# A change to a kernel

A Trainium2 kernel in raw Bass. Each change is traced through the code before it is run; then its result is given, and at the end why.

## The inputs

From the reference program:

~~~python
kernel_name = 'mk_decoder_preln_d1_seqx_r4_0ad0e3'
~~~

The reference program's inputs, by name, type and shape:

~~~text
x: float32 [8, 512, 256]
ctx_512: float32 [8, 512, 128]
L0_attn_W_qkv: float32 [768, 256]
L0_attn_b_qkv: float32 [768]
L0_attn_W_out: float32 [256, 256]
L0_attn_b_out: float32 [256]
L0_xattn_Wk: float32 [256, 256]
L0_xattn_bk: float32 [256]
L0_xattn_Wq: float32 [256, 256]
L0_xattn_bq: float32 [256]
L0_xattn_Wv: float32 [256, 256]
L0_xattn_bv: float32 [256]
L0_xattn_Wck: float32 [128, 256]
L0_xattn_bck: float32 [256]
L0_xattn_Wcq: float32 [256, 256]
L0_xattn_bcq: float32 [256]
L0_xattn_Wcv: float32 [128, 256]
L0_xattn_bcv: float32 [256]
L0_xattn_Wp: float32 [256, 256]
L0_xattn_bp: float32 [256]
L0_ffn_Wg: float32 [256, 16]
L0_ffn_w1: float32 [16, 256, 1024]
L0_ffn_w2: float32 [16, 1024, 256]
~~~

## The kernel

This version passes the check below. Parts that the changes do not touch are left out, as marked.

~~~python
from contextlib import ExitStack
import numpy as np
import concourse.bass as bass
from concourse import mybir
F32 = mybir.dt.float32
F16 = mybir.dt.float16
BF16 = mybir.dt.bfloat16
U32 = mybir.dt.uint32
ALU = mybir.AluOpType
ACT = mybir.ActivationFunctionType
AX_X = mybir.AxisListType.X
P = 128
NB, T, D, DC = 8, 512, 256, 128
H, HD = 16, 16
TT = T // P
FT = D // P
GH = 4
NG = H // GH
SLOTS = NG * TT * 2
S_UNITS = H * TT
RING_S = RING_K = 3
LEAD = 12
E, CAP, F = 16, NB * T // 16, 1024
FF = F // P
PART = 64
STACK = 3 * HD
MROWS = STACK + 2
PAIRS = H // 2
S_BANKS = ((1, 2), (0, 1), (2, 0)) * 10 + ((1, 2), (1, 0))
WSCALE = 16.0
MSCALE = 1024.0
SM_SCALE = HD ** -0.5
P_RING = 4
FILL_SLOTS = (17, 18, 22, 25, 30, 31)
PACKED = 16 * 2 * FT
FOLD_SLOT = 8
NEGMAX_SLOTS = {"negmax1": (5,), "negmax2": (13,), "negmax3": (21,), "negmax0": (29,)}
SLOTS_OF = {
    "first": {"xT0": (6,), "xT1": (7,), "proj0": (9,), "proj1": (11,), "proj2": (13,), "proj3": (15,),
              "ln": (2, 3, 4, 5), "lower": (14, 16, 18, 20), "store": (16, 18, 20, 22)},
    "second": {"v0": (2,), "v1": (4,), "xT0": (6,), "xT1": (7,), "proj0": (9,), "proj1": (11,), "proj2": (13,), "proj3": (15,),
               "ln": (2, 3, 4, 5), "lower": (14, 16, 30, 31), "store": (16, 30, 31, 31)},
    "AA": {"v0": (1,), "v1": (3,), "xT0": (7,), "xT1": (9,), "proj0": (11,), "proj1": (15,), "proj2": (19,),
           "proj3": (23,), "out0": (25,), "out1": (27,), "ln": (1, 3, 4, 6), "load": (2, 3, 6, 7, 8, 9, 10, 11),
           "split": (8, 10), "lower": (18, 22, 26, 30), "store": (20, 23, 30, 31), "recip": 7, "norm": 13, "attn": 15, "bias": 1},
    "AB": {"v0": (1,), "v1": (3,), "xT0": (7,), "xT1": (9,), "proj0": (15,), "proj1": (17,), "proj2": (19,), "proj3": (23,),
           "out0": (25,), "out1": (31,), "ln": (2, 3, 5, 6), "load": (1, 2, 3, 5, 6, 8, 9, 10),
           "split": (8, 10, 16, 18, 20, 24), "store": (18, 20, 22, 26), "recip": 5, "norm": 12, "attn": 20, "bias": 1},
    "AC": {"v0": (1,), "v1": (3,), "ctxT0": (7,), "proj0": (9,), "proj1": (11,), "proj2": (15,), "proj3": (17,),
           "out0": (23,), "out1": (31,), "load": (1, 3, 3, 6, 7, 9, 9, 10), "split": (8, 10, 12, 16, 18),
           "store": (12, 14, 18, 20), "recip": 8, "norm": 13, "attn": 15, "bias": 0},
    "BB": {"v0": (1,), "v1": (3,), "xT0": (9,), "xT1": (11,), "proj0": (15,), "proj1": (17,), "zT0": (15,), "zT1": (17,),
           "proj2": (19,), "logits0": (19,), "proj3": (23,), "count0": (23,), "out0": (25,), "out1": (27,),
           "ln": (2, 5, 6, 7), "load": (1, 2, 3, 6, 7, 8, 9, 10), "split": (10, 12, 16, 18, 20, 24), "store": (18, 20, 22, 26),
           "recip": 7, "norm": 11, "attn": 16, "route": (10, 11, 12, 13), "chain": (14, 19, 20, 23, 24),
           "scatter": (27, 27, 28, 28, 29, 30, 31, 31), "back": 13, "out": 17},
    "CC": {"v0": (1,), "v1": (3,), "ctxT0": (7,), "proj0": (9,), "proj1": (11,), "proj2": (15,), "proj3": (17,),
           "zT0": (19,), "zT1": (20,), "logits0": (23,), "out0": (24,), "count0": (27,), "out1": (28,),
           "load": (1, 2, 3, 6, 7, 8, 9, 10), "split": (8, 10, 12, 16, 18), "store": (12, 14, 18, 20), "recip": 8, "norm": 11,
           "attn": 20, "bias": 2, "route": (6, 9, 13, 15), "chain": (23, 25, 26, 28, 28), "exp": 24,
           "scatter": (29, 29, 30, 30, 30, 31, 31, 31), "back": 16, "out": 15},
    "end": {"out0": (8,), "out1": (9,), "zT0": (19,), "zT1": (20,), "logits0": (22,), "count0": (25,), "recip": 5, "norm": 6,
            "attn": 7, "route": (12, 13, 14, 15), "chain": (22, 23, 23, 25, 25), "scatter": (28, 28, 28, 28, 28, 28, 28, 28),
            "back": 15, "out": 14},
}
NO_ROW = 65536
NEG = -1e30
LN_EPS = 1e-5
def q_from(kind, kt):
    return kt * P if kind == "B" else 0
class Body:
    def __init__(self, kind, prev, nxt, nx2, n, dn=0, route=False):
        self.kind, self.prev, self.nxt, self.nx2, self.route = kind, prev, nxt, nx2, route
        self.parity = n % 2
        self.fin = prev if prev in ("A", "C") else None
        self.form = "first" if n == -2 else "second" if n == -1 else "end" if kind is None else "A" + nx2 if kind == "A" else kind + kind
        self.slots = SLOTS_OF[self.form]
        self.attn_slot, self.recip_slot, self.norm_slot = (self.slots.get(k) for k in ("attn", "recip", "norm"))
        self.scatter_slots, self.route_steps, self.chain_slots = (self.slots.get(k, ()) for k in ("scatter", "route", "chain"))
        self.ln_steps, self.load_slots = self.slots.get("ln", ()), self.slots.get("load", ())
        self.warm_rows = {16: 3} if kind == "B" else {0: 3}
        self.n, self.dn, self.ahead = n, dn, None
        self.base, self.stride, self.i = {}, {}, 0
    def at(self, sem, k=0):
        return self.base[sem] + self.i * self.stride.get(sem, 0) + k if self.stride.get(sem, 0) \
            else self.base[sem] + k
    def routed(self):
        return self.batch(-1 if self.kind is None else -2)
    def batch(self, ahead=0):
        n = self.n + ahead
        if n < NB:
            return n + self.dn * self.i if self.dn else n
        b = (n - NB) // 2
        return b + (self.dn // 2) * self.i if self.dn else b
    def counts(self):
        c, run, prep, had = {}, self.kind is not None, self.nxt, self.prev is not None
        c["scores_q"] = c["max_done"] = (2 * (SLOTS - LEAD) if run else 0) + (2 * LEAD if prep else 0)
        groups = (3 if run else 0) + (1 if prep else 0)
        c["negmax_hi"] = c["negmax_rows"] = groups
        c["negmax_in_0"] = 32 * ((1 if run else 0) + (1 if prep else 0))
        c["negmax_in_1"] = 64 if run else 0
        c["scores_k"] = c["exp_done"] = 2 * SLOTS if run else 0
        c["av_done"] = self.av_count(SLOTS - 1)
        c["av_out"] = (3 if run else 0) + (1 if had else 0)
        c["packed_0"] = PACKED * 2 if run else 0
        c["packed_1"] = (PACKED if run else 0) + (PACKED if had else 0)
        c["recip_done"] = c["attn_mul"] = int(had)
        c["attn_hi"] = c["attn_out"] = FT if self.n == 24 else int(self.fin is not None)
        c["recip_stored"] = 16 * int(had)
        c["recip_in"] = 16 * FT * int(had)
        c["attn_sum"] = FT if self.n == 24 else int(self.prev == "C")
        c["jobs_done"] = len(self.jobs())
        ln = int(self.nx2 in ("A", "B"))
        rt = int(self.route)
        c["bn_done"] = c["ln_var"] = c["ln_rstd"] = c["ln_out"] = ln + rt
        c["ln_step"] = 3 * (ln + rt)
        c["x_bias"] = int(self.kind == "A") + int(self.nx2 == "B")
        c["xT_out"] = c["xT_lo"] = 2 * ln
        c["ctx_in"] = 16 * int(self.nx2 == "C")
        c["ctxT_out"] = c["ctxT_lo"] = int(self.nx2 == "C")
        rope = 4 * int(self.nx2 == "A")
        for s in ("rope_in", "rope_cos", "rope_sin", "rope_out"):
            c[s] = rope
        c["swap_in_0"] = c["swap_in_1"] = 16 * rope if self.n >= 0 else 0
        for j in range(4):
            c[f"first_swap_{j}"] = 32 if self.n < 0 else 0
            c[f"first_stored_{j}"] = 32 if self.n == -2 else 0
        c["hi_out"] = c["lo_out"] = 4 if self.nx2 else 0
        c["staged"] = {"A": 2, "B": 6, "C": 5, None: 0}[self.nx2] if self.n >= 0 else 0
        c["parts_stored"] = 128 if self.nx2 and self.n > -2 else 0
        c["stack_in"] = 16 * len(LOADS) if prep else 0
        c["v_out"] = 2 if prep else 0
        c["x_out"] = 2 if self.fin else 0
        c["zT_out"] = 2 * rt
        c["route_dve"] = ROUTE_STEPS * rt
        c["route_exp"] = c["onehot_out"] = c["index_out"] = c["gate_set"] = rt
        c["scattered"] = c["back_scattered"] = 16 * TT * rt
        c["back_set"] = rt
        c["x_stored"] = 16 * rt
        return c
    def av(self, t):
        kind = self.kind if t >= 3 else self.prev
        if not kind or t % 2 == 0:
            return None
        unit = (t - 3) % SLOTS
        return t < 3, unit, q_from(kind, unit % 8 // 2)
    def av_count(self, t):
        return sum(self.av(i) is not None for i in range(t + 1))
    def jobs(self):
        slots = {**NEGMAX_SLOTS, **self.slots}
        names = []
        if self.nxt:
            names += ["v0", "v1", "negmax0"]
        if self.kind:
            names += ["negmax1", "negmax2", "negmax3"]
        if self.nx2 in ("A", "B"):
            names += ["xT0", "xT1"]
        if self.nx2 == "C":
            names += ["ctxT0"]
        if self.nx2:
            names += ["proj0", "proj1", "proj2", "proj3"]
        if self.fin:
            names += ["out0", "out1"]
        if self.route:
            names += ["zT0", "zT1", "logits0", "count0"]
        return sorted((slots[name][-1], name[:-1], int(name[-1]), slots[name][0]) for name in names)
    def bias_slot(self, which):
        return self.ln_steps[3] + 1 if which else self.slots["bias"]
    def staged(self, name, j):
        return {"xT": j + 1, "ctxT": 1, "proj": j + 1 + (2 if self.nx2 == "B" else 1)}[name]
    def freed(self, idx):
        if idx < 0 and self.n < 0:
            return ("jobs_done" if self.n == -2 else "rope_in"), 0
        if idx < 0:
            return self.before.freed(len(self.before.jobs()) - 1)[0], 0
        _, name, j, _ = self.jobs()[idx]
        if name == "proj" and self.n < 0:
            return "rope_in", 1
        if name == "proj" and self.nx2 == "A":
            return "rope_in", j + 1
        if self.n >= 0 and name in ("xT", "ctxT", "proj"):
            return "staged", self.staged(name, j)
        if name == "negmax":
            return "negmax_rows", (j if j else 4) if self.kind else 1
        return {"xT": ("xT_lo", j + 1), "ctxT": ("ctxT_lo", 1), "zT": ("zT_out", j + 1), "v": ("v_out", j + 1),
                "out": ("x_out", j + 1), "logits": ("route_dve", 2),
                "count": ("route_dve", 12)}[name]
ROUTE_STEPS = 18
LOADS = [(qk, hh, rows, kept) for qk, halves in ((0, ((0, 0, 1), (1, 0, 2))), (1, ((0, 0, 2), (2, 1, 1))))
         for rows, kept in ((half[0], half[1:]) for half in halves) for hh in range(2)]
def plan():
    blocks = [
        (1, [Body(None, None, None, "A", -2)]),
        (1, [Body(None, None, "A", "A", -1)]),
        (1, [Body("A", None, "A", "A", 0)]),
        (1, [Body("A", "A", "A", "A", n) for n in range(1, 6)]),
        (1, [Body("A", "A", "A", "B", 6)]),
        (1, [Body("A", "A", "B", "C", 7)]),
        (1, [Body("B", "A", "C", "B", 8)]),
        (1, [Body("C", "B", "B", "C", 9)]),
        (1, [b for n in range(10, 22, 2) for b in (Body("B", "C", "C", "B", n), Body("C", "B", "B", "C", n + 1, route=True))]),
        (1, [Body("B", "C", "C", None, 22)]),
        (1, [Body("C", "B", None, None, 23, route=True)]),
        (1, [Body(None, "C", None, None, 24, route=True)]),
    ]
    total = {}
    for (_, (first,)), (_, (second,)) in (blocks[0:2],):
        first.ahead = second
    in_order = [b for _, bodies in blocks for b in bodies]
    for before, b in zip(in_order, in_order[1:]):
        b.before = before
    for times, bodies in blocks:
        cycle = {}
        for b in bodies:
            for s, k in b.counts().items():
                b.base[s] = total.get(s, 0) + cycle.get(s, 0)
                cycle[s] = cycle.get(s, 0) + k
        for b in bodies:
            b.stride = dict(cycle) if times > 1 else {}
        for s, k in cycle.items():
            total[s] = total.get(s, 0) + k * times
    return blocks, total
def stretches(eng, blocks):
    for times, bodies in blocks:
        if times == 1:
            for b in bodies:
                yield b
        else:
            with eng.Fori(0, times) as i:
                for b in bodies:
                    b.i = i
                    yield b
                    b.i = 0
def need(eng, sem, value):
    if not isinstance(value, int) or value > 0:
        eng.wait_ge(sem, value)
def build(nc, a):
    blocks, total = plan()
    ctx = ExitStack()
    with ctx:
        def sb(name, shape, dt):
            return ctx.enter_context(nc.sbuf_tensor(name, shape, dt))
        def sem(name):
            return ctx.enter_context(nc.semaphore(name))
        parts_dram = nc.dram_tensor("parts_scratch", [2, 2, 2, 2, HD, PAIRS * T], F16).ap()
        recip_dram = nc.dram_tensor("recip_scratch", [H, T], F32).ap()
        rows_dram = nc.dram_tensor("rows_scratch", [E * CAP, D], F32).ap()
        back_dram = nc.dram_tensor("back_scratch", [E * CAP, D + 2], F32).ap()
        psS = ctx.enter_context(nc.psum_tensor("psS", [P, RING_S, T], F32))
        psK = ctx.enter_context(nc.psum_tensor("psK", [P, RING_K, T], F32))
        psO = ctx.enter_context(nc.psum_tensor("psO", [P, T], F32))
        psM = ctx.enter_context(nc.psum_tensor("psM", [P, T], F32))
        X = sb("X", [P, NB, TT * D], F32)
        stack = sb("stack", [P, 2, 2, PAIRS * T], F16)
        spare = sb("spare", [P, 8192], F32)
        probs = sb("probs", [P, P_RING, 2, T], F32)
        V = sb("V", [P, 2, TT, H * 2 * HD], F32)
        parts = sb("parts", [P, 2, FT, 2, T], F16)
        xn = sb("xn", [P, TT, D], F32)
        xT = sb("xT", [P, 2, FT, T], F16)
        U = sb("U", [P, 2, T], F32)
        packed = sb("packed", [P, FT, T], F32)
        sums = sb("sums", [P, 64], F32)
        recip = sb("recip", [P, 64], F32)
        recipB = sb("recipB", [P, FT, T], F32)
        attn = sb("attn", [P, 2, FT, T], F16)
        spread = attn[:, :, :, :].rearrange("p a f t -> p (a f t)").bitcast(F32)[:, 0:2 * D].rearrange("p (w k n) -> p w k n", w=2, k=FT)
        wo1 = sb("wo1", [P, 2, FT, D], F16)
        wx = sb("wx", [P, 4, 2, FT, D], F16)
# ... lines 270 to 284 left out
        staging = shared[:, 2048:3072].rearrange("p (s t) -> p s t", s=2)
        back = shared[:, 3072:3072 + TT * (D + 2)].rearrange("p (t d) -> p t d", t=TT)
        bias_vT = sb("bias_vT", [P, 3, FT], F32)
        bias_o = sb("bias_o", [P, 2, D], F32)
# ... lines 289 to 351 left out
        def s_unit(b, t, j):
            u = 2 * (t + LEAD) + j
            later = u >= S_UNITS
            return later, u % S_UNITS, 2 * t + j if b.kind else 2 * t + j - 2 * (SLOTS - LEAD)
        def pair_of(u):
            return u // 8, u % 8 // 2
        def has_s(b, later):
            return b.nxt if later else b.kind
        products = ((0, 0), (0, 1), (1, 0))
        def product(out, left, right, ks, part=0, parts=1):
            steps = [(k, x, y) for k in ks for x, y in products]
            for k, x, y in steps[len(steps) * part // parts:len(steps) * (part + 1) // parts]:
                mm = nc.tensor.matmul(out, left(x, k), right(y, k), start=(k, x, y) == steps[0], stop=(k, x, y) == steps[-1])
            return mm
        def stack_of(parity, q_or_k):
            return stack[:, parity, q_or_k, :].rearrange("p (h t) -> p h t", h=PAIRS)
        def v_of(parity):
            return V[:, parity, :, :].rearrange("p k (h c) -> p k h c", h=H)
        def job_bank(b, name, j):
            if b.n < 0 and name == "proj" and j:
                return psK[:, j - 1, :]
            if b.n == 24 and name in ("out", "zT"):
                return {("out", 0): psM[:, :], ("out", 1): psK[:, 0, :], ("zT", 0): psK[:, 1, :], ("zT", 1): psK[:, 2, :]}[name, j]
            return psM[:, :]
        def rope_bufs(b, j):
            if b.n < 0:
                return first_x[:, j, :], first_s[:, j, :], U[:, j % 2, :]
            return rope_x[:, j % 2, :], rope_s[:, j % 2, :], rope_c[:, j % 2, :]
        def stage_of(b, name, j):
            if b.nx2 == "A":
                return rope_x[:, j, :]
            return staging[:, (j + 1) % 2 if b.nx2 == "C" and name == "proj" else j % 2, :]
        def swapped(b, j):
            return (f"first_swap_{j}", 32) if b.n < 0 else (f"swap_in_{j % 2}", 32 * (j // 2 + 1))
        def evacuated(b, t):
            if t == 1 and b.prev:
                return NG - 1
            return t // 8 - 1 if b.kind and t > 1 and t % 8 == 1 else None
        def expert_hi(act, e, c, loaded, which):
            src, dst, came, used, out = ((w1_sb[c], w1_parts[c], ew1_in[c], (hid_done, e * 4 - 4), w1_hi),
                                         (w2_sb[c], w2_parts[c], ew2_in[c], (y_done, e - 1), w2_hi))[which]
            act.wait_ge(came, loaded)
            need(act, *used)
            for k in range(2):
                n = src.shape[1] // 2
                o = nc.scalar.mul(dst[:, 0, n * k:n * (k + 1), :], src[:, n * k:n * (k + 1), :], WSCALE)
            o.then_inc(out, 1)
        block = ctx.enter_context(nc.Block())
        @block.sync
        def _(sp):
# ... lines 402 to 408 left out
            for j, src in enumerate((a["L0_attn_b_qkv"][2 * D:3 * D], a["L0_xattn_bv"], a["L0_xattn_bcv"])):
                with nc.allow_non_contiguous_dma("a bias per feature, once"):
                    sp.dma_start(bias_vT[:, j, :], src.rearrange("(f p) -> p f", p=P)).then_inc(bias_in, 16)
            def load_x(n):
                sp.dma_start(X[:, n, :].rearrange("p (t d) -> p t d", t=TT),
                             a["x"][n].rearrange("(t p) d -> p t d", p=P)).then_inc(later_x[n - 2], 16)
            def load_weights():
                sp.dma_start(raw_o, a["W_out_T"].rearrange("(k p) n -> p k n", p=P)).then_inc(w_in, 16)
                for j, name in enumerate(("L0_xattn_Wq", "L0_xattn_Wk", "L0_xattn_Wv", "L0_xattn_Wcq")):
                    sp.dma_start(raw_x[:, j, :, :], a[name].rearrange("(k p) n -> p k n", p=P)).then_inc(w_in, 16)
                sp.dma_start(raw_c[:, 0, :], a["L0_xattn_Wck"]).then_inc(w_in, 16)
                sp.dma_start(raw_c[:, 1, :], a["L0_xattn_Wcv"]).then_inc(w_in, 16)
                sp.dma_start(raw_p, a["L0_xattn_Wp"].rearrange("(k p) n -> p k n", p=P)).then_inc(w_in, 16)
                sp.dma_start(wg[:, :, :], a["L0_ffn_Wg"].rearrange("(k p) n -> p k n", p=P)).then_inc(w_in, 16)
            rows_flat, back_flat = (d.rearrange("(p r) d -> p (r d)", p=P) for d in (rows_dram, back_dram))
            def clear(k):
                dst = rows_flat if k < 16 else back_flat
                n = 512 if k < 32 else 64
                sp.dma_start(dst[:, 512 * (k % 16 if k < 32 else 16):][:, 0:n], zeros[:, 0:n]).then_inc(rows_zero, 16)
            def first_loads(which):
                for qk, hh, at, (kept, n) in [load for load in LOADS if load[1] == which]:
                    sp.wait_ge(s[f"first_stored_{2 * hh + qk}"], 32)
                    row = PART * hh + HD * at
                    sp.dma_start(stack[row:row + HD * n, 0, qk, :], parts_dram[0, qk, hh, kept:kept + n].rearrange("s d n -> (s d) n")
                                 ).then_inc(s["stack_in"], 16)
            for b in stretches(sp, blocks):
                np_ = 1 - b.parity
                jobs = b.jobs()
                for t in range(SLOTS):
# ... lines 438 to 446 left out
                    if b.n == -2 and t == 15:
                        sp.wait_ge(spare_set, 2)
                        for par in range(2):
                            for hh in range(2):
                                sp.dma_start(stack[PART * hh + STACK:PART * hh + MROWS, par, 1, :], mconst).then_inc(stack_set, 16)
                    if b.route and t == b.slots["out"]:
                        need(sp, s["x_out"], b.at("x_out", 0 if b.kind else 2))
                        gb = b.routed()
# ... lines 455 to 488 left out
                    if t == b.recip_slot and b.prev:
                        sp.wait_ge(s["recip_done"], b.at("recip_done", 1))
                        sp.dma_start(recip_dram.rearrange("h (c t) -> (h c) t", c=8), recip[:, :]).then_inc(s["recip_stored"], 16)
                        sp.wait_ge(s["recip_stored"], b.at("recip_stored", 16))
                        for ft in range(FT):
# ... lines 494 to 505 left out
                    for slot, name, j, _ in jobs:
                        if name != "proj":
                            continue
                        ft, qk = j // 2, j % 2
                        if t == b.slots["store"][j]:
                            sp.wait_ge(s["lo_out"], b.at("lo_out", j + 1))
                            for half in range(2):
# ... lines 513 to 529 left out
            def load_rows(e, c):
                sp.dma_start(rows_sb[c], rows_dram[bass.ds(e * CAP, CAP), :].rearrange("(s p) m -> p s m", p=P)
                             ).then_inc(rows_in[c], 16)
# ... lines 533 to 548 left out
        def _(pe):
            def keep_warm(out, n):
                for _ in range(n):
                    nc.tensor.matmul(out, wo1[:, 0, 0, 0:P], wo1[:, 0, :, :], start=True, stop=True, skip_group_check=True)
            def keep_last(b, name, j):
                if (name, j) == ("out", 0):
                    pe.wait_ge(s["max_done"], total["max_done"])
                    for done, k, n in (("recip_done", 1, 6), ("recip_stored", 16, 12), ("recip_in", 16 * FT, 5), ("attn_mul", 1, 4),
                                       ("attn_sum", 1, 2)):
                        pe.wait_ge(s[done], b.at(done, k))
                        keep_warm(psS[:, 0, :], n)
                if (name, j) == ("zT", 0):
                    for done, k, n in (("x_out", 2, 6), ("ln_var", 1, 4), ("ln_rstd", 1, 7)):
                        pe.wait_ge(s[done], b.at(done, k))
                        keep_warm(psS[:, 0, :], n)
            pe.wait_ge(cst_in, 16)
            for b in stretches(pe, blocks):
# ... lines 566 to 576 left out
                for t in range(SLOTS):
# ... lines 578 to 653 left out
                    for idx, (slot, name, j, first) in enumerate(jobs):
# ... lines 655 to 663 left out
                        if name == "xT" or name == "zT":
                            route = name == "zT"
                            ln_no = int(b.nx2 in ("A", "B")) + 1 if route else 1
                            pe.wait_ge(s["ln_out"], b.at("ln_out", ln_no))
                            for tt in range(TT):
# ... lines 669 to 684 left out
                                def w(x, k):
                                    if b.nx2 == "A":
                                        return wqkv[:, x, k, qk * D + ft * P:qk * D + (ft + 1) * P]
                                    return wx[:, 3 if b.nx2 == "C" else qk, x, k, ft * P:(ft + 1) * P]
# ... lines 689 to 705 left out
                        elif name == "out":
                            pe.wait_ge(s["attn_out"], b.at("attn_out", FT if b.n == 24 else 1))
                            w = wo1 if b.fin == "A" else wp
                            for i in range(2 * part // n_parts, 2 * (part + 1) // n_parts):
                                tt = 2 * j + i
                                mm = product(bank[:, i * D:(i + 1) * D], lambda x, k: attn[:, x, k, tt * P:(tt + 1) * P],
                                             lambda y, k: w[:, y, k, :], range(FT))
                        elif name == "logits":
# ... lines 714 to 743 left out
            def transpose_rows(c, loaded, free):
                pe.wait_ge(rows_in[c], loaded)
                need(pe, rows_lo, free)
                for m in range(FT):
                    for st in range(2):
                        mm = nc.tensor.transpose(psR[c][:, m * CAP + st * P:m * CAP + (st + 1) * P],
                                                 rows_sb[c][:, st, m * P:(m + 1) * P], ident)
                mm.then_inc(rowsT_done, 1)
            def hidden(e, c):
                pe.wait_ge(w1_lo, e + 1)
                pe.wait_ge(rows_lo, e + 1)
                for f2 in range(FF // 2):
                    need(pe, hid_lo, e * 4 + f2 - 3)
                    for i in range(2):
                        f = 2 * f2 + i
                        mm = product(psH[f2][:, i * CAP:(i + 1) * CAP], lambda x, k: w1_parts[c][:, x, k, f * P:(f + 1) * P],
                                     lambda y, k: rowsT[c][:, y, k, :], range(FT))
                    mm.then_inc(hid_done, 1)
            def output(e, c, free):
                pe.wait_ge(w2_lo, e + 1)
                pe.wait_ge(hid_lo, e * 4 + 4)
                need(pe, y_out, free)
                for st in range(2):
                    mm = product(psY[c][:, st * D:(st + 1) * D], lambda x, f: hT[c][:, x, f, st * P:(st + 1) * P],
                                 lambda y, f: w2_parts[c][:, y, f, :], range(FF))
                mm.then_inc(y_done, 1)
# ... lines 770 to 789 left out
        def _(act):
            act.dma_start(consts[:, :], a["consts"]).then_inc(cst_in, 16)
            for j, name in enumerate(("A_bq", "A_bk", "L0_xattn_bq", "L0_xattn_bk", "L0_xattn_bcq", "L0_xattn_bck")):
                src = a["L0_attn_b_qkv"][D * j:D * (j + 1)] if j < 2 else a[name]
                with nc.allow_non_contiguous_dma("a bias per feature, once"):
                    act.dma_start(bias_qk[:, j, :], src.rearrange("(f p) -> p f", p=P)).then_inc(wqkv_in, 16)
                if j == 1:
# ... lines 797 to 799 left out
            for b in stretches(act, blocks):
# ... lines 801 to 805 left out
                for t in range(SLOTS):
# ... lines 807 to 817 left out
                    if b.n == 24 and t == b.attn_slot:
                        for ft in range(FT):
                            act.wait_ge(s["attn_sum"], b.at("attn_sum", ft + 1))
                            nc.scalar.copy(attn[:, 0, ft, :], recipB[:, ft, :]).then_inc(s["attn_hi"], 1)
                    elif b.fin and t == b.attn_slot:
                        act.wait_ge(*((s["attn_mul"], b.at("attn_mul", 1)) if b.fin == "A" else
                                      (s["attn_sum"], b.at("attn_sum", 1))))
                        need(act, s["x_out"], b.at("x_out"))
                        nc.scalar.copy(attn[:, 0, :, :], recipB[:, :, :]).then_inc(s["attn_hi"], 1)
                    if b.n == 24 and t == 3:
                        act.wait_ge(s["av_done"], total["av_done"])
# ... lines 829 to 853 left out
                    for idx, (slot, name, j, first) in enumerate(jobs):
                        if slot == t and name in ("xT", "zT", "ctxT", "proj", "negmax", "v"):
# ... lines 856 to 872 left out
                            elif name == "proj":
                                ft, qk = j // 2, j % 2
                                bias = bias_qk[:, 2 * "ABC".index(b.nx2) + qk, ft:ft + 1]
                                if b.nx2 == "A":
                                    need(act, s["rope_out"], b.at("rope_out", j - (3 if b.n < 0 else 1)))
                                    nc.scalar.activation(rope_bufs(b, j)[0], job_bank(b, name, j), ACT.Identity, bias=bias,
                                                         scale=1.0 / WSCALE).then_inc(s["rope_in"], 1)
                                else:
                                    if j > 1:
                                        act.wait_ge(s["lo_out"], b.at("lo_out", j - 1))
                                    nc.scalar.activation(stage_of(b, name, j), psM[:, :], ACT.Identity, bias=bias
                                                         ).then_inc(s["staged"], 1)
                            else:
# ... lines 886 to 888 left out
                                nc.scalar.mul(mrows[:, 0, :], psM[0:TT * GH, 0:P], 1.0 / MSCALE).then_inc(s["negmax_hi"], 1)
                        if name == "proj" and b.nx2 == "A" and t == b.slots["lower"][j]:
                            act.wait_ge(s["rope_out"], b.at("rope_out", j + 1))
                            if b.n == -1:
# ... lines 893 to 895 left out
                            nc.scalar.copy(parts[:, j % 2, j // 2, 0, :], rope_bufs(b, j)[1]).then_inc(s["hi_out"], 1)
                        if name == "logits" and t == b.slots.get("exp", slot):
                            act.wait_ge(s["route_dve"], b.at("route_dve", 2))
                            nc.scalar.activation(rt[:, 1, :], rt[:, 0, :], ACT.Exp).then_inc(s["route_exp"], 1)
            def rows_high(e, c):
                act.wait_ge(rowsT_done, e + 1)
                need(act, hid_done, e * 4 - 4)
                nc.scalar.copy(rowsT[c][:, 0, :, :], psR[c].rearrange("p (m s) -> p m s", m=FT)).then_inc(rows_hi, 1)
            def relu_high(e, c, f2):
                act.wait_ge(hid_done, e * 4 + f2 + 1)
                if f2 == 0:
                    need(act, y_done, e - 1)
                nc.scalar.activation(hT[c][:, 0, 2 * f2:2 * f2 + 2, :], psH[f2].rearrange("p (f s) -> p f s", f=2), ACT.Relu
                                     ).then_inc(hid_hi, 1)
            def step(e, c, loaded, ahead=True):
                relu_high(e, c, 0)
                if ahead:
                    expert_hi(act, e + 1, 1 - c, loaded, 0)
                for f2 in range(1, 4):
                    relu_high(e, c, f2)
                if ahead:
                    rows_high(e + 1, 1 - c)
                    expert_hi(act, e + 1, 1 - c, loaded, 1)
# ... lines 919 to 929 left out
        def _(dve):
# ... lines 931 to 933 left out
            def expert_lo(e, c, which):
                src, dst, hi, out = ((w1_sb[c], w1_parts[c], w1_hi, w1_lo), (w2_sb[c], w2_parts[c], w2_hi, w2_lo))[which]
                dve.wait_ge(hi, e + 1)
                nc.vector.scalar_tensor_tensor(out=dst[:, 1, :, :], in0=src, scalar=WSCALE, in1=dst[:, 0, :, :],
                                               op0=ALU.mult, op1=ALU.subtract).then_inc(out, 1)
            def split_low(high, low, k):
                dve.wait_ge(w_hi, k)
                nc.vector.scalar_tensor_tensor(out=low[0], in0=low[1], scalar=WSCALE, in1=high[0],
                                               op0=ALU.mult, op1=ALU.subtract).then_inc(w_lo, 1)
# ... lines 943 to 971 left out
            for b in stretches(dve, blocks):
                np_ = 1 - b.parity
                jobs = b.jobs()
                ln = int(b.nx2 in ("A", "B"))
                for t in range(SLOTS):
                    if b.nx2 == "B" and t == b.ln_steps[0]:
                        need(dve, s["x_out"], b.at("x_out"))
                    if b.route and t == b.route_steps[0]:
                        need(dve, s["x_out"], b.at("x_out", 0 if b.kind else 2))
                    for j in range(2):
# ... lines 982 to 993 left out
                    if t == b.recip_slot and b.prev:
                        dve.wait_ge(s["packed_0"], b.at("packed_0"))
                        dve.wait_ge(s["packed_1"], b.at("packed_1", PACKED))
                        need(dve, s["recip_stored"], b.at("recip_stored"))
                        nc.vector.reciprocal(recip[:, :], sums[:, :]).then_inc(s["recip_done"], 1)
                    if b.n == 24 and t == 5:
                        for which in range(2):
# ... lines 1001 to 1009 left out
                        for ft in range(FT):
                            dve.wait_ge(s["attn_hi"], b.at("attn_hi", ft + 1))
                            nc.vector.tensor_tensor(attn[:, 1, ft, :], recipB[:, ft, :], attn[:, 0, ft, :], ALU.subtract
                                                    ).then_inc(s["attn_out"], 1)
                        for which in range(2):
                            expert_lo(1, 1, which)
                    if ln and t in b.ln_steps and b.n != -1:
                        if b.nx2 == "A" and t == b.ln_steps[0]:
                            if b.n < 0:
# ... lines 1019 to 1078 left out
                    for idx, (slot, name, j, first) in enumerate(jobs):
# ... lines 1080 to 1091 left out
                        elif name == "out":
# ... lines 1093 to 1097 left out
                            if b.n == 24:
                                dve.wait_ge(s["x_out"], b.at("x_out", j + 1))
                                layernorm(b, b.batch(-1), b.route_steps[j], b.route_steps, 1)
                    if b.route:
                        if b.kind or t > 13:
                            layernorm(b, b.routed(), t, b.route_steps, ln + 1)
                        def chain(ins, k):
                            ins.then_inc(s["route_dve"], 1)
                            dve.wait_ge(s["route_dve"], b.at("route_dve", k))
                        def wide(j):
                            return rt[:, j, :].rearrange("p (t e) -> p t e", e=E)
                        def over(j):
                            return rs[:, j, :, None].to_broadcast([P, TT, E])
                        gb = b.routed()
                        idx = [i for i, job in enumerate(jobs) if job[1] == "logits"][0]
                        if t == b.chain_slots[0]:
                            dve.wait_ge(s["jobs_done"], b.at("jobs_done", idx + 1))
                            logits = psM[:, 0:TT * E].rearrange("p (t e) -> p t e", e=E)
                            chain(nc.vector.tensor_reduce(rs[:, 0, :], logits, AX_X, ALU.max), 1)
                            chain(nc.vector.tensor_tensor(wide(0), logits, over(0), ALU.subtract), 2)
                        if t == b.chain_slots[1]:
                            dve.wait_ge(s["route_exp"], b.at("route_exp", 1))
                            chain(nc.vector.tensor_reduce(rs[:, 1, :], wide(1), AX_X, ALU.add), 3)
                            chain(nc.vector.reciprocal(rs[:, 2, :], rs[:, 1, :]), 4)
                            chain(nc.vector.tensor_tensor(wide(2), wide(1), over(2), ALU.mult), 5)
                            chain(nc.vector.tensor_reduce(rs[:, 3, :], wide(2), AX_X, ALU.max), 6)
                        if t == b.chain_slots[2]:
                            chain(nc.vector.tensor_tensor(wide(3), wide(2), over(3), ALU.is_ge), 7)
                            chain(nc.vector.scalar_tensor_tensor(out=rt[:, 4, :], in0=rt[:, 3, :], scalar=-1000.0,
                                                                 in1=expert_no, op0=ALU.mult, op1=ALU.add), 8)
                            chain(nc.vector.tensor_reduce(rs[:, 4, :], wide(4), AX_X, ALU.min), 9)
                            chain(nc.vector.tensor_tensor(wide(5), wide(4), over(4), ALU.is_equal), 10)
                            nc.vector.tensor_copy(onehot[:, :], rt[:, 5, :]).then_inc(s["onehot_out"], 1)
                        if t == b.chain_slots[3]:
                            dve.wait_ge(s["jobs_done"], b.at("jobs_done", idx + 2))
                            before = psM[:, 0:TT * E].rearrange("p (t e) -> p t e", e=E)
                            chain(nc.vector.tensor_tensor(wide(0), before, filled[:, None, :].to_broadcast([P, TT, E]), ALU.add), 11)
                            chain(nc.vector.tensor_tensor(filled[:, :], psM[:, TT * E:(TT + 1) * E], filled[:, :], ALU.add), 12)
                        if t == b.chain_slots[4]:
                            chain(nc.vector.tensor_tensor(wide(1), wide(0), wide(5), ALU.mult), 13)
                            chain(nc.vector.tensor_reduce(rs[:, 5, :], wide(1), AX_X, ALU.add), 14)
                            chain(nc.vector.tensor_scalar(rs[:, 6, :], rs[:, 5, :], float(CAP), None, ALU.is_lt), 15)
                            chain(nc.vector.tensor_scalar(rs[:, 7, :], rs[:, 5, :], 1000.0 * CAP, None, ALU.add), 16)
                            chain(nc.vector.scalar_tensor_tensor(out=rs[:, 8, :], in0=rs[:, 4, :], scalar=float(CAP),
                                                                 in1=rs[:, 7, :], op0=ALU.mult, op1=ALU.add), 17)
                            chain(nc.vector.tensor_scalar(rs[:, 9, :], rs[:, 6, :], -float(NO_ROW), float(NO_ROW),
                                                          ALU.mult, ALU.add), 18)
                            need(dve, s["back_set"], b.at("back_set", 1))
                            nc.vector.tensor_copy(back[:, :, D + 1], token_no)
                            nc.vector.tensor_tensor(scatter_to[:, :], rs[:, 8, :], rs[:, 9, :], ALU.add
                                                    ).then_inc(s["index_out"], 1)
                            nc.vector.tensor_scalar(token_no, token_no, -float(T), None, ALU.add)
            def rows_low(e, c):
                dve.wait_ge(rows_hi, e + 1)
                nc.vector.tensor_tensor(rowsT[c][:, 1, :, :], psR[c].rearrange("p (m s) -> p m s", m=FT), rowsT[c][:, 0, :, :],
                                        ALU.subtract).then_inc(rows_lo, 1)
            def relu_low(e, c, split=False):
                for f2 in range(FF // 2):
                    if split and f2 == 1:
                        expert_lo(e + 1, 1 - c, 0)
                    dve.wait_ge(hid_hi, e * 4 + f2 + 1)
                    nc.vector.scalar_tensor_tensor(out=hT[c][:, 1, 2 * f2:2 * f2 + 2, :], in0=psH[f2].rearrange("p (f s) -> p f s", f=2),
                                                   scalar=0.0, in1=hT[c][:, 0, 2 * f2:2 * f2 + 2, :],
                                                   op0=ALU.max, op1=ALU.subtract).then_inc(hid_lo, 1)
            def result(e, c, loaded, put):
                dve.wait_ge(back_in[c], loaded)
                dve.wait_ge(y_done, e + 1)
                need(dve, put_done[c], put)
                nc.vector.tensor_scalar(put_to[:, c, :], back_sb[c][:, :, D + 1], -1.0, float(NO_ROW), ALU.mult, ALU.add)
                for st in range(2):
                    o = nc.vector.scalar_tensor_tensor(out=eo_sb[c][:, st, :], in0=psY[c][:, st * D:(st + 1) * D],
                                                       scalar=back_sb[c][:, st, D:D + 1], in1=back_sb[c][:, st, 0:D],
                                                       op0=ALU.mult, op1=ALU.add)
                o.then_inc(y_out, 1)
            def step(e, c, loaded, put):
                relu_low(e, c, split=True)
                rows_low(e + 1, 1 - c)
                result(e - 1, 1 - c, loaded, put)
                expert_lo(e + 1, 1 - c, 1)
# ... lines 1177 to 1188 left out
        def _(pool):
            pool.wait_ge(misc_set, 2)
            def constants():
                nc.gpsimd.memset(zeros, 0.0).then_inc(spare_set, 1)
                pair = float(np.array([MSCALE, MSCALE], np.float16).view(np.float32)[0])
                nc.gpsimd.memset(mconst.bitcast(F32), pair).then_inc(spare_set, 1)
            def rstd_of(b, k):
                need(pool, s["ln_var"], b.at("ln_var", k))
                nc.gpsimd.tensor_tensor(rstd[:, :], lnt[:, 6, :], minus_half[:, :], ALU.pow).then_inc(s["ln_rstd"], 1)
            def split(b, name, j):
                src = stage_of(b, name, j)
                pool.wait_ge(s["staged"], b.at("staged", b.staged(name, j)))
# ... lines 1201 to 1211 left out
            for b in stretches(pool, blocks):
                jobs = b.jobs()
                ln = int(b.nx2 in ("A", "B"))
                for t in range(SLOTS):
                    for slot, name, j, _ in jobs:
                        if b.n >= 0 and (name in ("xT", "ctxT") or name == "proj" and b.nx2 != "A") \
                                and t == b.slots["split"][b.staged(name, j) - 1]:
                            split(b, name, j)
                    if ln and t == b.ln_steps[1] and b.n != -1:
                        rstd_of(b, 1)
                    if b.n == -2 and t == b.ln_steps[1]:
# ... lines 1223 to 1243 left out
                    if b.fin and b.kind and t == b.attn_slot + 1:
                        pool.wait_ge(s["attn_hi"], b.at("attn_hi", 1))
                        nc.gpsimd.tensor_tensor(attn[:, 1, :, :], recipB[:, :, :], attn[:, 0, :, :], ALU.subtract
                                                ).then_inc(s["attn_out"], 1)
                    for slot, name, j, _ in jobs:
# ... lines 1249 to 1253 left out
                        if name == "proj" and b.nx2 == "A" and b.n > -2:
# ... lines 1255 to 1257 left out
                            if t == slot + 1:
# ... lines 1259 to 1268 left out
                                nc.gpsimd.tensor_tensor(rs_, rs_, rc, ALU.add
                                                        ).then_inc(s["rope_out"], 1)
                            if t == b.slots["lower"][j]:
                                pool.wait_ge(s["hi_out"], b.at("hi_out", j + 1))
                                nc.gpsimd.tensor_tensor(parts[:, j % 2, j // 2, 1, :], rs_, parts[:, j % 2, j // 2, 0, :],
                                                        ALU.subtract).then_inc(s["lo_out"], 1)
                    if b.route and t == b.route_steps[1]:
                        rstd_of(b, ln + 1)
                    if b.route and t == b.slots["back"]:
                        need(pool, s["back_scattered"], b.at("back_scattered"))
                        need(pool, s["x_out"], b.at("x_out", 0 if b.kind else 2))
                        gb = b.routed()
                        nc.gpsimd.tensor_copy(back[:, :, 0:D], X[:, bass.ds(gb, 1), :].rearrange("p o (t d) -> p (o t) d", t=TT)
                                              ).then_inc(s["back_set"], 1)
                    if b.route and t == b.scatter_slots[0]:
                        pool.wait_ge(s["index_out"], b.at("index_out", 1))
                        nc.gpsimd.tensor_tensor(back[:, :, D], rs[:, 3, :], gate_scale[:, :], ALU.mult).then_inc(s["gate_set"], 1)
                        pool.wait_ge(rows_zero, 16 * 33)
                        pool.wait_ge(s["gate_set"], b.at("gate_set", 1))
                    if b.route:
                        for part in [i for i, slot in enumerate(b.scatter_slots) if slot == t]:
                            if b.kind:
                                pool.wait_ge(s["av_done"], b.at("av_done", b.av_count(t)))
                            tt = part % TT
                            to, rows, done = ((rows_dram, xn, s["scattered"]) if part < TT else
                                              (back_dram, back, s["back_scattered"]))
                            nc.gpsimd.indirect_dma_start(
                                out=to[:, :], out_offset=bass.IndirectOffsetOnAxis(ap=scatter_to[:, tt:tt + 1], axis=0),
# ... lines 1297 to 1299 left out
            def load_back(e):
                nc.gpsimd.dma_start(back_sb[e % 2], back_dram[e * CAP:(e + 1) * CAP, :].rearrange("(s p) m -> p s m", p=P)
                                    ).then_inc(back_in[e % 2], 16)
# ... lines 1303 to 1317 left out
def _constants():
# ... lines 1319 to 1322 left out
    before = (i[:, None] < i[None, :]).astype(np.float32)
    number = np.tile(np.arange(E, dtype=np.float32), (P, TT))
# ... lines 1325 to 1332 left out
def kernel(**inputs):
# ... lines 1334 to 1348 left out
    for name, v in arrays.items():
        feed[f"in_{name}_dram"] = v
        aps[name] = nc.dram_tensor(f"in_{name}_dram", v.shape, _mybir.dt.from_np(v.dtype), kind="ExternalInput").ap()
    aps["out"] = nc.dram_tensor("out_0_dram", (NB, T, D), _mybir.dt.from_np(_np.dtype("float32")), kind="ExternalOutput").ap()
# ... lines 1353 to 1356 left out
~~~

## The check

Each version is built for the chip and then run in the instruction-level simulator with its race detector on. The run must end, and the outputs must be finite and agree with the reference within bounds. A version can fail by a data race, a semaphore race, a deadlock, NaN or inf, wrong values, a read of memory that it has not written, or a refusal by the build. The simulator fills memory that was never written with NaN and refuses most reads of bytes that still belong to an earlier tile.

## Change 1, to the kernel above

~~~diff
--- before.py
+++ after.py
@@ -40,25 +40,23 @@
               "ln": (2, 3, 4, 5), "lower": (14, 16, 18, 20), "store": (16, 18, 20, 22)},
     "second": {"v0": (2,), "v1": (4,), "xT0": (6,), "xT1": (7,), "proj0": (9,), "proj1": (11,), "proj2": (13,), "proj3": (15,),
                "ln": (2, 3, 4, 5), "lower": (14, 16, 30, 31), "store": (16, 30, 31, 31)},
-    "AA": {"v0": (1,), "v1": (3,), "xT0": (7,), "xT1": (9,), "proj0": (11,), "proj1": (15,), "proj2": (19,),
-           "proj3": (23,), "out0": (25,), "out1": (27,), "ln": (1, 3, 4, 6), "load": (2, 3, 6, 7, 8, 9, 10, 11),
-           "split": (8, 10), "lower": (18, 22, 26, 30), "store": (20, 23, 30, 31), "recip": 7, "norm": 13, "attn": 15, "bias": 1},
-    "AB": {"v0": (1,), "v1": (3,), "xT0": (7,), "xT1": (9,), "proj0": (15,), "proj1": (17,), "proj2": (19,), "proj3": (23,),
-           "out0": (25,), "out1": (31,), "ln": (2, 3, 5, 6), "load": (1, 2, 3, 5, 6, 8, 9, 10),
-           "split": (8, 10, 16, 18, 20, 24), "store": (18, 20, 22, 26), "recip": 5, "norm": 12, "attn": 20, "bias": 1},
+    "AA": {"v0": (1,), "v1": (3,), "xT0": (9,), "xT1": (11,), "proj0": (15,), "proj1": (17,), "proj2": (20,),
+           "proj3": (23,), "out0": (25,), "out1": (31,), "ln": (1, 3, 6, 8), "load": (2, 3, 6, 7, 8, 9, 10, 11),
+           "split": (10, 12), "lower": (21, 24, 27, 29), "store": (24, 26, 29, 31), "recip": 7, "norm": 13, "attn": 15, "bias": 1},
+    "AB": {"v0": (1,), "v1": (3,), "xT0": (9,), "xT1": (11,), "proj0": (15,), "proj1": (17,), "proj2": (19,), "proj3": (23,),
+           "out0": (25,), "out1": (31,), "ln": (1, 3, 6, 8), "load": (1, 2, 3, 5, 6, 8, 9, 10),
+           "split": (10, 12, 16, 18, 20, 24), "store": (18, 20, 22, 26), "recip": 7, "norm": 13, "attn": 19, "bias": 1},
     "AC": {"v0": (1,), "v1": (3,), "ctxT0": (7,), "proj0": (9,), "proj1": (11,), "proj2": (15,), "proj3": (17,),
            "out0": (23,), "out1": (31,), "load": (1, 3, 3, 6, 7, 9, 9, 10), "split": (8, 10, 12, 16, 18),
            "store": (12, 14, 18, 20), "recip": 8, "norm": 13, "attn": 15, "bias": 0},
-    "BB": {"v0": (1,), "v1": (3,), "xT0": (9,), "xT1": (11,), "proj0": (15,), "proj1": (17,), "zT0": (15,), "zT1": (17,),
-           "proj2": (19,), "logits0": (19,), "proj3": (23,), "count0": (23,), "out0": (25,), "out1": (27,),
-           "ln": (2, 5, 6, 7), "load": (1, 2, 3, 6, 7, 8, 9, 10), "split": (10, 12, 16, 18, 20, 24), "store": (18, 20, 22, 26),
-           "recip": 7, "norm": 11, "attn": 16, "route": (10, 11, 12, 13), "chain": (14, 19, 20, 23, 24),
-           "scatter": (27, 27, 28, 28, 29, 30, 31, 31), "back": 13, "out": 17},
+    "BB": {"v0": (1,), "v1": (3,), "xT0": (9,), "xT1": (11,), "proj0": (15,), "proj1": (17,), "proj2": (19,), "proj3": (23,),
+           "out0": (25,), "out1": (27,), "ln": (1, 3, 6, 8), "load": (1, 2, 3, 6, 7, 8, 9, 10),
+           "split": (10, 12, 16, 18, 20, 24), "store": (18, 20, 22, 26), "recip": 7, "norm": 13, "attn": 16},
     "CC": {"v0": (1,), "v1": (3,), "ctxT0": (7,), "proj0": (9,), "proj1": (11,), "proj2": (15,), "proj3": (17,),
-           "zT0": (19,), "zT1": (20,), "logits0": (23,), "out0": (24,), "count0": (27,), "out1": (28,),
-           "load": (1, 2, 3, 6, 7, 8, 9, 10), "split": (8, 10, 12, 16, 18), "store": (12, 14, 18, 20), "recip": 8, "norm": 11,
-           "attn": 20, "bias": 2, "route": (6, 9, 13, 15), "chain": (23, 25, 26, 28, 28), "exp": 24,
-           "scatter": (29, 29, 30, 30, 30, 31, 31, 31), "back": 16, "out": 15},
+           "zT0": (19,), "zT1": (22,), "logits0": (23,), "out0": (25,), "count0": (28,), "out1": (27,),
+           "load": (1, 2, 3, 6, 7, 8, 9, 10), "split": (8, 10, 12, 16, 18), "store": (12, 14, 18, 20), "recip": 7, "norm": 11,
+           "attn": 20, "bias": 2, "route": (2, 4, 8, 10), "chain": (24, 26, 27, 28, 29), "exp": 25,
+           "scatter": (30, 30, 30, 31, 31, 31, 31, 31), "back": 16, "out": 15},
     "end": {"out0": (8,), "out1": (9,), "zT0": (19,), "zT1": (20,), "logits0": (22,), "count0": (25,), "recip": 5, "norm": 6,
             "attn": 7, "route": (12, 13, 14, 15), "chain": (22, 23, 23, 25, 25), "scatter": (28, 28, 28, 28, 28, 28, 28, 28),
             "back": 15, "out": 14},
~~~

### Trace

1. Hunk by hunk; only `SLOTS_OF` rows change.
 - "AA": `xT` 7/9→9/11; `proj` 11/15/19/23→15/17/20/23; `out1` 27→31; `ln`, `split`, `lower`, `store` move. These touch `rope_x`, `rope_s`, `parts`, `xn`, `psM`.
 - "AB": `xT` 9/11; `ln` (1,3,6,8); first two `split` entries 10/12; `recip` 7, `norm` 13, `attn` 19.
 - "BB": every routing key goes (`zT`, `logits0`, `count0`, `route`, `chain`, `scatter`, `back`, `out`); `ln` (1,3,6,8), `norm` 13.
 - "CC": `zT1` 22, `out0`/`out1` 25/27, `count0` 28, `recip` 7, `route` (2,4,8,10), `chain` (24,26,27,28,29), `exp` 25, `scatter` 30 and 31.
 No shape, buffer, semaphore or instruction is added.

2. Do the removed BB keys raise a KeyError? The form BB comes from `Body("B", ...)` at n = 8, the even n from 10 to 20, and 22. None carries `route=True`. `jobs()` adds `zT`, `logits`, `count` only under `if self.route`. `b.slots["out"]` and `b.slots["back"]` stand behind `b.route and`. `__init__` takes `route`, `chain`, `scatter` with `.get(k, ())`. The counts use `rt = int(self.route)` = 0. The removed keys were unused in the printed code.

3. CC job order. The routed CC bodies are n = 11, 13, ..., 21 with prev "B", so `fin` is None and no `out` job exists; `out0`/`out1` are unused. n = 23 is also routed, with nxt and nx2 None. Sorted for n = 11: v0 1, v1 3, negmax1 5, ctxT0 7, proj0 9, proj1 11, negmax2 13, proj2 15, proj3 17, zT0 19, negmax3 21, zT1 22, logits0 23, count0 28, negmax0 29.
 DVE takes `idx` of logits and waits `jobs_done` at `idx + 2`. Could another job now sit between logits and count? With `out` absent, no: the next entry is count0. The wait still names the right job. For n = 23 the same two stay adjacent.

4. Job zT1 now follows negmax3 in the shared bank `psM`. `freed` for zT0 gives `zT_out` 1, for negmax3 `negmax_rows` 3, for zT1 `zT_out` 2. Each value is by name and j, so a reordering does not confuse them. The PE line that waits on `freed` is left out. The evacuation of zT0 at slot 19 does not depend on zT1, so negmax3 can proceed.

5. CC routing chain, traced for a cycle. Slot 23: PE logits, after zT (PE and ACT at 22). Slot 24: DVE chain values 1, 2, after `jobs_done` `idx + 1`. Slot 25: ACT waits `route_dve` 2 and increments `route_exp`. Slot 26: DVE waits `route_exp`, chain 3 to 6. Slot 27: chain 7 to 10, then `onehot_out`. Slot 28: PE count; DVE waits for it and reads `psM`, chain 11, 12. Slot 29: negmax0 on PE follows `freed` = `route_dve` 12, issued by DVE at 28. DVE at 29 does 13 to 18 and `index_out`. Slot 30: Pool waits `index_out`. Every producer on another engine that DVE's chain waits for is at an earlier slot, except count, where PE issues at 28 and DVE waits at 28. PE's count needs only slot 27 work. No cycle.

6. Scatter. `scatter` has eight entries: parts 0 to 2 at 30, 3 to 7 at 31, all eight issued once, so `scattered` and `back_scattered` each gain 64 = `16 * TT`. `scatter_slots[0]` = 30 sets the gate first. `pool.wait_ge(s["av_done"], b.at("av_done", b.av_count(t)))` waits on PE's work up to the same slot at most; PE does not wait there on Pool's scatter. The next BB `ln` starts at slot 1 and writes `xn` later; its wait on `scattered` would be in the left-out `layernorm`. Moving the scatter slots does not alter the target of a wait on `scattered`, since its count comes from `base`.

7. CC `route` at 2, 4, 8, 10. DVE at slot 2: `need(dve, s["x_out"], b.at("x_out", 0 if b.kind else 2))`. In n = 11 the base includes BB n = 10's two `x_out`, which is the out job of batch n − 2, and `routed()` is `batch(-2)`. So the early read has its X. Pool `rstd_of` at 4 waits `ln_var`, before DVE's step at 8. `out` 15 and `back` 16 keep the `x_out` wait. `back_set` at 16 precedes DVE's `need` at 29.

8. LN in AA, AB, BB: steps 1, 3, 6, 8, with Pool `rstd_of` at 3 and xT0 at 9, after `ln_out`. `bias_slot(1)` becomes 8 + 1 = 9, still after the last step. In AB, xT1 at 11 is followed by split 12; staged indices 1, 2 match `split[0]` = 10, `split[1]` = 12. proj0 at 15 is later.

9. AA rope. Buffers alternate by `j % 2`. Formerly lower0 (18) preceded proj2 (19); now lower0 is 21 and proj2 is 20. Is `rope_s[0]` overwritten, or does a cycle arise? ACT's proj2 needs `rope_out` at j − 1 = 1, set by Pool at slot 16, so `rope_x[0]` is safe. Pool at t = 21 walks jobs in order: proj0's lower (reads `rs_` of buffer 0) comes before proj2's `slot + 1` rope. Lower0 waits `hi_out` 1, which ACT issues at 21 after `rope_out` 1. Nothing there needs proj2's rope. At 24 the same holds for proj1's lower and proj3's rope.
 The swap DMA that fills `rope_s` is left out. The old slots alone gave no order between Pool's lower0 read and that DMA: `rope_in` comes from ACT, which at proj2 has not waited on `lo_out`. If the SP queue waits on `lo_out` 1 before it, SP stalls at 20 until 21, and lower0 on ACT and Pool at 21 needs only earlier SP work (loads end at 11). The issuer and its wait are not printed, so this stays a residual risk.

10. AA stores: 24, 26, 29, 31 wait `lo_out` 1..4, issued by Pool at 21, 24, 27, 29. Split 10/12 releases `rope_x` before proj0 at 15.

11. AA `out1` at 31. For n = 1..5 it is now the last job, so the next body's first job uses `before.freed(last)[0]` = `x_out`, offset 0, that is, base after both increments. For n = 0, `fin` is None and negmax0 at 29 is last. Both resolve. `need(act, s["x_out"], b.at("x_out"))` at attn 15 is then already due.

12. Attention finish: AB recip 7, norm 13, attn 19, Pool subtract 20, out0 25. BB recip 7, norm 13, attn 16, out0 25. CC recip 7 with the same `packed` waits. Ordered.

13. Weighing. Riskiest is AA's proj2 at 20 ahead of lower0 at 21; on Pool the job order, and on ACT `need(act, s["rope_out"], ...)`, close the visible part, while the swap's wait is unseen. A deadlock or race there is possible but not shown. The printed lines support a pass as the forecast.

Verdict before the run: it passes the check (chance of passing: 77 in 100).

### Result

The version passed the check. It also gave the right result on a Trainium2 chip.

## Why change 1 passed

A near version deadlocked:

~~~text
DeadlockException: Deadlock detected!
simulate(): machine quiescent with 15 timeline(s) still parked — deadlock:
  Core 0: DVE waits for ACT, ACT waits for PE, PE waits for DVE.
  The program has branches, so an instruction said to be still to come may never run.
  Core 0: DVE is stuck at I-21357 (TensorScalarPtr, kernel.py:1084): negmax_hi (Sem102) is 48 and must be >= 49. ACT I-16695 (Activation, 
~~~

From that version to this one:

~~~diff
--- before.py
+++ after.py
@@ -56,5 +56,5 @@
            "zT0": (19,), "zT1": (22,), "logits0": (23,), "out0": (25,), "count0": (28,), "out1": (27,),
            "load": (1, 2, 3, 6, 7, 8, 9, 10), "split": (8, 10, 12, 16, 18), "store": (12, 14, 18, 20), "recip": 7, "norm": 11,
-           "attn": 20, "bias": 2, "route": (2, 4, 8, 10), "chain": (24, 26, 27, 29, 29), "exp": 25,
+           "attn": 20, "bias": 2, "route": (2, 4, 8, 10), "chain": (24, 26, 27, 28, 29), "exp": 25,
            "scatter": (30, 30, 30, 31, 31, 31, 31, 31), "back": 16, "out": 15},
     "end": {"out0": (8,), "out1": (9,), "zT0": (19,), "zT1": (20,), "logits0": (22,), "count0": (25,), "recip": 5, "norm": 6,
~~~

The closest place is the routed "CC" body around slot 29, where negmax0 follows count0 in `psM`. `freed` releases count0 at `("route_dve", 12)`, and DVE produces value 12 in `b.chain_slots[3]`. On DVE the job loop `for idx, (slot, name, j, first) in enumerate(jobs):` stands before `if b.route:` in the same slot.

`"chain": (24, 26, 27, 28, 29)` keeps it right: values 11 and 12 are issued in slot 28, after count0 and before any negmax0 work at 29.

The near version differs only in `29` for that entry. DVE then meets negmax0 first and waits for `negmax_hi`; ACT waits for PE's negmax0; PE waits for `route_dve` 12, which stands behind DVE's wait. The message gives this ring of engines and DVE's semaphore; that PE's wait is on `route_dve` 12 follows from `freed`. Its numbers fit: by `counts()`, `negmax_hi` is 1 after n = -1 and 45 after n = 10, so in n = 11 negmax1 to negmax3 bring 48 and negmax0 is the 49th. The body is inferred from that count; the waiting lines themselves are left out.

The rule, from code and message: an engine must issue a bank's release before it waits on the bank's next job. The original kernel also has 28 in that place. The chip run was right too.

The trace in hindsight. Step 5 decided it: "negmax0 on PE follows `freed` = `route_dve` 12, issued by DVE at 28". It did not say that DVE's own negmax0 wait precedes the chain code within slot 29, which is why 28 and not 29 is needed. Step 13 ranked AA's proj2 as riskiest, while the near run failed in the CC chain. The pass settles, for these runs, the AA swap order left open in step 9 and the PE waits behind steps 4 to 6. Steps 4, 6 and 9 rested partly on left-out lines: PE's `freed` wait, `layernorm`, and the swap DMA with its wait.

To carry over. When slots of a static schedule move, check for each shared PSUM bank that the engine releasing one job issues that release before its own wait on the next job in the bank, including the code order within one slot.
